# A change to a kernel

A Trainium2 kernel in raw Bass. Each change is traced through the code before it is run; then its result is given, and at the end why.

## The inputs

From the reference program:

~~~python
kernel_name = 'mk_adaln_d1_jaxref_r4_516c7d'
~~~

The reference program's inputs, by name, type and shape:

~~~text
L0_attn_x: float32 [2, 1024, 512]
L0_attn_W_K: float32 [16, 128, 512]
L0_attn_W_Q: float32 [16, 128, 512]
L0_attn_W_V: float32 [16, 128, 512]
L0_attn_W_O: float32 [512, 2048]
L0_ffn_Wg: float32 [512, 8]
L0_ffn_bg: float32 [8]
L0_ffn_Wgate: float32 [6, 512, 256]
L0_ffn_bgate: float32 [6, 256]
L0_ffn_Wup: float32 [6, 512, 256]
L0_ffn_bup: float32 [6, 256]
L0_ffn_Wdown: float32 [6, 256, 512]
L0_ffn_bdown: float32 [6, 512]
L0_ffn_Ws_up: float32 [512, 512]
L0_ffn_bs_up: float32 [512]
L0_ffn_Ws_down: float32 [512, 512]
L0_ffn_bs_down: float32 [512]
L0_c: float32 [2, 512]
L0_wmod: float32 [512, 3072]
~~~

## The kernel

This version passes the check below. Parts that the changes do not touch are left out, as marked.

~~~python
from contextlib import ExitStack
import concourse.bass as bass
from concourse import mybir
F32 = mybir.dt.float32
F32R = mybir.dt.float32r
ACT = mybir.ActivationFunctionType
ALU = mybir.AluOpType
AX = mybir.AxisListType
P = 128
EPS = 1e-5
MASKED = -1e10
def block_kernel(nc, x_in, w_attn, w_mod, c_T, w_router, b_router, w_routed, w_shared_up, w_shared_down,
                 b_shared_up, b_down, out):
    B, S, D = x_in.shape
    H = w_attn.shape[0]
    DC = D // P
    QT = S // P
    NT = B * QT
    W = 512
    NG = S // W
    TG = B * NG
    TPG = W // P
# ... lines 23 to 26 left out
    HC = w_shared_down.shape[2] // D
    HID = HC * P
    SCALE = float(P) ** -0.5
    TOPK = NR
    y_dram = nc.dram_tensor("y_scratch", (B, S, D), F32, kind="Internal").ap()
    x2_dram = nc.dram_tensor("x2_scratch", (B, S, D), F32, kind="Internal").ap()
    def tiles(dram, group):
        b, g = divmod(group, NG)
        return dram[b, g * W:(g + 1) * W, :].rearrange("(t p) d -> p t d", p=P)
# ... lines 36 to 38 left out
    with ExitStack() as ctx:
        def sb(name, shape, dt, c=ctx):
            return c.enter_context(nc.sbuf_tensor(name, shape, dt))
        def sem(name):
            return ctx.enter_context(nc.semaphore(name))
# ... lines 44 to 51 left out
        sc_wide = sb("sc_wide", [P, DC * B, P], F32)
        NLN = 2 * TG
        st = sb("st", [P, NLN, TPG, 6], F32)
# ... lines 55 to 60 stand in the diff
        w_gd[1] = [sb(f"w_gd_{part}1", [P, 2, HC * D], F32R) for part in ("hi", "lo")]
        attn = ExitStack()
        hT_hi = sb("hT_hi", [P, DC, S], F32R, attn)
        hT_lo = sb("hT_lo", [P, DC, S], F32R, attn)
        with ExitStack() as ln:
            x_sb = sb("x_sb", [P, NG, TPG, D], F32, ln)
        def qk(par):
            return [sb(f"{name}{par}", [P, S], F32R, attn) for name in ("q_hi", "q_lo", "k_hi", "k_lo")]
        def values_sb(par):
            return [sb(f"{name}{par}", [P, QT, P], F32R, attn) for name in ("v_hi", "v_lo")]
        qk_even = qk(0)
        vT = sb("vT", [P, NG, W], F32, attn)
        wqkv_raw = sb("wqkv_raw", [P, 2, 3, DC, P], F32, attn)
# ... lines 74 to 82 stand in the diff
        z_hi = sb("z_hi", [P, S], F32R, attn)
        z_lo = sb("z_lo", [P, S], F32R, attn)
        with ExitStack() as mod:
            wmod = sb("wmod", [P, 3, DC, D], F32, mod)
            mod_rows = sb("mod_rows", [B, 2, D], F32, mod)
        pT_hi = [sb(f"pT_hi{g}", [P, 4 * (g + 1), W], F32R, attn) for g in range(NG)]
        pT_lo = [sb(f"pT_lo{g}", [P, 4 * (g + 1), W], F32R, attn) for g in range(NG)]
        ga_row = sb("ga_row", [P, B, D], F32, attn)
        nmax = sb("nmax", [P, QT], F32, attn)
        rsum = sb("rsum", [P, 2, QT], F32, attn)
        rinv = sb("rinv", [P, 2, QT], F32, attn)
        attn.close()
# ... lines 95 to 101 stand in the diff
        route_tmp = xb[:, 0].rearrange("p t d -> p (t d)")
        wf_land = sb("wf_land", [P, 3 * HC * D + 2 * HC], F32)
        wf_raw = wf_land[:, 0:3 * HC * D].rearrange("p (a f) -> p a f", a=3)
        bgu_raw = wf_land[:, 3 * HC * D:].rearrange("p (a c) -> p a c", a=2)
        wr_raw = sb("wr_raw", [P, DC, E], F32)
        wr_hi = sb("wr_hi", [P, DC, E], F32R)
        wr_lo = sb("wr_lo", [P, DC, E], F32R)
        br = sb("br", [E, 1], F32)
        bsu = sb("bsu", [P, NSH, HC], F32)
# ... lines 111 to 120 stand in the diff
        with ExitStack() as gates:
            gateT = sb("gateT", [E, TG, W], F32, gates)
        wT = sb("wT", [3 * NB, TG, W], F32R)
        gb_row = sb("gb_row", [P, B, D], F32)
        bd_raw = sb("bd_raw", [3 * NB, D], F32)
        bd = sb("bd", [3 * NB, D], F32R)
# ... lines 127 to 136 left out
        ps_s = [ps(f"ps_s{k}", [P, 2, W]) for k in range(2)]
        ps_t = [ps(f"ps_t{k}", [P, W]) for k in range(2)]
        ps_g = [ps(f"ps_g{k}", [P, W]) for k in range(2)]
# ... lines 140 to 147 left out
        def score_pieces(i):
            return (1, P * (i + 1)) if P * (i + 1) <= W else (2, P * (i + 1) // 2)
# ... lines 150 to 167 left out
        x_loaded = [sem(f"x_loaded{g}") for g in range(NG)]
        ln_stat = sem("ln_stat")
        ln_agg = sem("ln_agg")
# ... lines 171 to 176 stand in the diff
        ln_hi = sem("ln_hi")
        ln_hi_odd = sem("ln_hi_odd")
        rows_done = sem("rows_done")
# ... lines 180 to 186 left out
        wo_split = sem("wo_split")
# ... lines 188 to 201 left out
        pv_done = sem("pv_done")
        z_hi_done = sem("z_hi_done")
        z_lo_done = sem("z_lo_done")
        rinv_ready = sem("rinv_ready")
        wo_done = sem("wo_done")
        acc_done = sem("acc_done")
# ... lines 208 to 214 stand in the diff
        x2_ready = sem("x2_ready")
        x2_stored = sem("x2_stored")
        wr_rounded = sem("wr_rounded")
        wr_split = sem("wr_split")
        wf_loaded = sem("wf_loaded")
        gd_rounded = sem("gd_rounded")
        gd_split = sem("gd_split")
        up_rounded = sem("up_rounded")
# ... lines 223 to 249 left out
        UNITS = H
        ATT = B * UNITS
        @block.sync
        def _(sp):
            sp.dma_start(cT[:, :, :], c_T).then_inc(cT_loaded, 16)
            mod_v = w_mod.rearrange("(k p) n -> p k n", p=P)
            def load_mod(v, dst):
                sp.dma_start(dst, mod_v[:, :, v * D:(v + 1) * D]).then_inc(wmod_loaded[v], 16)
            def load_x(b):
                for g in range(NG):
                    sp.dma_start(x_sb[:, g], tiles(x_in, NG * b + g)).then_inc(x_loaded[g], 16)
            def load_qkv(head, par):
                sp.dma_start(wqkv_raw[:, par].rearrange("p k c n -> p (k c n)"),
                             w_attn[bass.ds(head, 1), :, 0:3 * D].rearrange("o p n -> p (o n)")) \
                  .then_inc(wqkv_loaded[par], 16)
            def load_wo(head, par):
                sp.dma_start(wo_raw[:, par], w_attn[bass.ds(head, 1), :, 3 * D:4 * D].rearrange("o p n -> p (o n)")) \
                  .then_inc(wo_loaded[par], 16)
            def stream(U, head_qkv, head_wo, par):
# ... lines 269 to 271 left out
                if head_wo is not None:
                    sp.wait_ge(wo_split, U + 1)
                    load_wo(head_wo, par)
            load_mod(0, wmod[:, 0])
            sp.dma_start(x_sb[:, 0], tiles(x_in, 0)).then_inc(x_loaded[0], 16)
            load_mod(1, wmod[:, 1])
            for g in range(1, NG):
                sp.dma_start(x_sb[:, g], tiles(x_in, g)).then_inc(x_loaded[g], 16)
# ... lines 280 to 285 left out
            for b in range(B):
                u0 = b * UNITS
                with sp.Fori(0, UNITS // 2 - 2) as it:
# ... lines 289 to 291 left out
                stream(u0 + UNITS - 4, UNITS - 1, UNITS - 2, 0)
                stream(u0 + UNITS - 3, 0 if more else None, UNITS - 1, 1)
                if more:
                    stream(u0 + UNITS - 2, 1, 0, 0)
                    sp.wait_ge(score_done, QT * (u0 + UNITS - 1))
                    load_x(b + 1)
                    stream(u0 + UNITS - 1, 2, 1, 1)
                else:
                    sp.wait_ge(proj_done, 6 * ATT)
                    sp.wait_ge(vtr_done, 2 * ATT)
                    sp.wait_ge(score_done, QT * (ATT - 1))
# ... lines 303 to 310 stand in the diff
                        sp.dma_start(tiles(y_dram, NG * b + g), acc[:, TPG * g:TPG * (g + 1), :]) \
                          .then_inc(y_stored, 16)
            def load_shared(m):
# ... lines 314 to 316 left out
            sp.dma_start(wr_raw[:, :, :], w_router).then_inc(small_loaded, 16)
            sp.dma_start(br[:, :], b_router).then_inc(small_loaded, 16)
            sp.dma_start(bsu[:, :, :], b_shared_up).then_inc(small_loaded, 16)
            load_mod(5, wmod2[:, 2])
# ... lines 321 to 330 stand in the diff
                if tg == 0:
                    sp.wait_ge(y_ready, NT)
                    for part in range(3):
                        sp.dma_start(bd_raw[part * NB:(part + 1) * NB, :], b_down).then_inc(bd_loaded, 16)
                if tg == 1:
                    sp.wait_ge(gd_split, 1)
                    load_shared(1)
            sp.wait_ge(gd_split, NSH)
            with sp.Fori(0, NR) as n:
                sp.wait_ge(up_split, n + 1)
                sp.dma_start(wf_land[:, :], w_routed[bass.ds(n, 1)].rearrange("o p f -> p (o f)")) \
                  .then_inc(wf_loaded, 32)
            sp.wait_ge(x2_stored, 16 * TG)
            sp.wait_ge(down_done, NT * (NM - 1))
            for tg in range(2):
                sp.dma_start(x2b[:, tg % 2], tiles(x2_dram, tg)).then_inc(x2b_loaded[tg % 2], 16)
            for tg in range(TG):
                halves = 2 if tg == TG - 1 else 1
                for half in range(halves):
# ... lines 350 to 352 left out
                    sp.dma_start(tiles(out, tg)[:, n * half:n * (half + 1), :], F[:, t:t + n, :]) \
                      .then_inc(out_stored, 16)
                if tg + 2 < TG:
                    sp.dma_start(x2b[:, tg % 2], tiles(x2_dram, tg + 2)).then_inc(x2b_loaded[tg % 2], 16)
            sp.wait_ge(out_stored, 16 * (TG + 1))
        @block.gpsimd
        def _(pool):
# ... lines 360 to 374 left out
            pool.wait_ge(const_done, 4)
            nc.gpsimd.affine_select(out=rest_rows[:, :], in_=rest_rows[:, :], compare_op=ALU.is_ge, fill=0.0,
                                    base=2 * NB - 1, pattern=[[-1, 1]], channel_multiplier=-1) \
# ... lines 378 to 388 stand in the diff
                        pool.wait_ge(wqkv_loaded[par], 16 * loads)
                    if after_all:
                        pool.wait_ge(proj_done, 6 * unit)
                    elif not first:
# ... lines 393 to 395 left out
                    nc.gpsimd.tensor_tensor(wqkv_lo[:, k], wqkv_raw[:, par, k], wqkv_hi[:, k].bitcast(F32),
                                            ALU.subtract).then_inc(wqkv_split, 1)
            def split_wo(unit, par, loads, first=False):
# ... lines 399 to 401 left out
                round_to(wo_hi[:, None, :], wo_raw[:, par:par + 1]).then_inc(wo_rounded, 1)
                pool.wait_ge(wo_rounded, unit + 1)
                nc.gpsimd.tensor_tensor(wo_lo[:, :], wo_raw[:, par], wo_hi[:, :].bitcast(F32),
                                        ALU.subtract).then_inc(wo_split, 1)
            half = UNITS // 2
            for b in range(B):
                u0 = b * UNITS
# ... lines 409 to 412 left out
                nc.gpsimd.memset(acc[:, :, :], 0.0).then_inc(acc_zeroed, 1)
# ... lines 414 to 417 left out
                    split_wo(u0 + 1 + 2 * it, 1, b * half + it + 1)
                    split_qkv(u0 + 3 + 2 * it, 1, b * half + it + 2)
                    split_wo(u0 + 2 + 2 * it, 0, b * half + it + 2)
# ... lines 421 to 440 stand in the diff
            nc.gpsimd.tensor_tensor(wr_lo[:, :, :], wr_raw[:, :, :], wr_hi[:, :, :].bitcast(F32),
                                    ALU.subtract).then_inc(wr_split, 1)
            def split_slice(m, par):
# ... lines 444 to 447 left out
                nc.gpsimd.tensor_tensor(lo[:, :, :], wf_raw[:, 0:2], hi[:, :, :].bitcast(F32), ALU.subtract) \
                  .then_inc(gd_split, 1)
            def split_up(n, par):
# ... lines 451 to 454 left out
                pool.wait_ge(gd_split, n + NSH + 1)
                nc.gpsimd.tensor_tensor(lo[:, :, :], wf_raw[:, 2:3], hi[:, :, :].bitcast(F32), ALU.subtract) \
# ... lines 457 to 465 stand in the diff
            with pool.Fori(0, NR // 2) as it:
                for par in range(2):
# ... lines 468 to 472 left out
        def _(act):
            nc_act = nc.scalar
            act.wait_ge(cT_loaded, 16)
            nc_act.activation(sc[:, :, :], cT[:, :, :], ACT.Exp, scale=-1.0).then_inc(silu_exp, 1)
# ... lines 477 to 482 stand in the diff
                    bank = banks[dc % len(banks)]
                    nc_act.activation(bank, bank, ACT.Identity, bias=mod_cols[:, vec * DC + dc, b:b + 1],
                                      scale=mod_cols[:, (vec + 1) * DC + dc, b:b + 1]).then_inc(ln_affine, 1)
                    if dc % 2 == 0:
                        act.wait_ge(ln_affine, DC * G + dc + 1)
                        nc_act.activation(dst_hi[:, dc, col:col + W], bank, ACT.Copy).then_inc(ln_hi, 1)
            def proj_hi(unit, par, k, banks=[ps_g[n][:, :] for n in PROJ_BANK], order=range(6)):
# ... lines 490 to 492 left out
                if k < 4:
                    dst = (q_hi, k_hi)[k // 2][par]
                    nc_act.activation(dst[:, g * W:(g + 1) * W], bank, ACT.Copy,
                                      scale=SCALE if k < 2 else 1.0).then_inc(qk_hi_done, 1)
                else:
                    nc_act.activation(vT[:, g, :], bank, ACT.Copy).then_inc(vT_copied, 1)
            def v_round(unit, par, g, bank):
                act.wait_ge(vtr_done, 2 * unit + g + 1)
                nc_act.activation(v_hi[par][:, 4 * g:4 * g + 4, :], bank.rearrange("p (j h) -> p j h", h=P),
                                  ACT.Copy).then_inc(v_hi_done, 1)
            def softmax_exp(unit, par, i):
                act.wait_ge(rowmax, QT * unit + i + 1)
                pieces, n = score_pieces(i)
                nc_act.activation(probs[:, i % 2, 0:pieces * n].rearrange("p (a n) -> p a n", n=n),
                                  ps_s[i % 2][:, 0:pieces, 0:n], ACT.Exp, bias=nmax[:, i:i + 1],
                                  accum_out=rsum[:, par, i:i + 1]).then_inc(exp_done, 1)
            def p_round(unit, i):
                for k in range(FIRST_PG[i], FIRST_PG[i + 1]):
                    _, j, n = P_GROUPS[k]
                    act.wait_ge(pT_done, NPG * unit + k + 1)
                    nc_act.activation(p_block(pT_hi, i, j, n), p_bank(k, n), ACT.Copy).then_inc(p_hi_done, 1)
            def z_round(unit, g):
                act.wait_ge(pv_done, 2 * unit + g + 1)
                nc_act.activation(z_hi[:, g * W:(g + 1) * W], ps_g[PV_BANK[g]][:, :], ACT.Copy) \
                      .then_inc(z_hi_done, 1)
            def slot(U, par, has_prev=True, has_next=True, also=lambda i: None):
                nxt = lambda k: proj_hi(U + 1, 1 - par, k) if has_next else None
                softmax_exp(U, par, 0)
                softmax_exp(U, par, 1)
                nxt(0)
                p_round(U, 0)
                softmax_exp(U, par, 2)
                if has_prev:
                    z_round(U - 1, 1)
                nxt(1)
                p_round(U, 1)
                softmax_exp(U, par, 3)
                nxt(2)
                p_round(U, 2)
                softmax_exp(U, par, 4)
                nxt(3)
                p_round(U, 3)
                also(3)
                softmax_exp(U, par, 5)
                nxt(4)
                p_round(U, 4)
                also(4)
# ... lines 540 to 545 stand in the diff
                softmax_exp(U, par, 7)
                p_round(U, 6)
                also(6)
# ... lines 549 to 560 stand in the diff
                if b == 0:
                    layer_norm_sd(0)
                    for n in range(2):
                        act.wait_ge(rows_done, n + 1)
                        nc_act.activation(mod_rows[:, n, :], ps_g[n][0:B, :], ACT.Copy).then_inc(rows_copied, 1)
                    act.wait_ge(mod_read, 1)
                    layer_norm_sd(1)
                    layer_norm_out(0, hT_hi, 0, LN_BANKS[0], 0, 0)
                for g in range(1, NG):
                    layer_norm_out(NG * b + g, hT_hi, g * W, LN_BANKS[g], 0, b)
                for k in FIRST_ORDER:
                    proj_hi(u0, 0, k, FIRST_PROJ, FIRST_ORDER)
                for g in range(NG):
                    v_round(u0, 0, g, ps_t[g])
                slot(u0, 0, has_prev=False)
# ... lines 576 to 585 stand in the diff
                act.wait_ge(gate_done, HC * step + c + 1)
                if not first:
                    act.wait_ge(hid_lo_done, HC * step - HC + c + 1)
                nc_act.activation(hid[:, c, :], ps_gu[c][0], ACT.Silu, bias=bias(c)).then_inc(silu_done, 1)
            def hidden_hi(step, tg, shared=False):
                for c in range(HC):
                    if shared:
                        act.wait_ge(silu_done, HC * step + c + 1)
# ... lines 594 to 603 stand in the diff
                for c in range(HC):
# ... lines 605 to 613 stand in the diff
            def copy_mixT(tg):
                act.wait_ge(mixT_done, tg + 1)
                nc_act.activation(wT[:, tg, :], ps_gu[tg % 2][1][0:3 * NB, :], ACT.Copy).then_inc(mixT_read, 1)
            for m in range(1, NSH):
                for tg in range(TG):
                    if m == 1 and tg == 0:
                        act.wait_ge(route_shift, 1)
                        nc_act.activation(sel[:, :, :], gs[:, :, :], ACT.Exp).then_inc(route_exp, 1)
                    for c in range(HC):
# ... lines 623 to 627 left out
            with act.Fori(0, NR // 2) as it:
                for par in range(2):
                    n = 2 * it + par
                    act.wait_ge(bgu_ready, n + 1)
                    for tg in range(TG):
                        for c in range(HC):
# ... lines 634 to 636 left out
        def _(dve):
# ... lines 638 to 643 left out
            v.tensor_tensor(sc[:, :, :], sc[:, :, :], cT[:, :, :], ALU.mult).then_inc(silu_step, 1)
# ... lines 645 to 649 left out
            def layer_norm_stats(G, src):
                for t in range(TPG):
                    v.bn_stats(st[:, G, t], src[:, t]).then_inc(ln_stat, 1)
                for t in range(TPG):
                    dve.wait_ge(ln_stat, TPG * G + t + 1)
                    v.bn_aggr(mv[:, G, t], st[:, G, t]).then_inc(ln_agg, 1)
                dve.wait_ge(ln_agg, TPG * (G + 1))
                v.tensor_scalar_add(sd[:, G], mv[:, G, :, 1], EPS).then_inc(ln_var, 1)
# ... lines 658 to 666 stand in the diff
            def layer_norm_rest(G, dst_hi, dst_lo, col, banks, chunks=range(DC)):
                for dc in chunks:
                    if dc % 2 == 0:
                        dve.wait_ge(ln_hi, (DC * G + dc) // 2 + 1)
                    else:
                        dve.wait_ge(ln_affine, DC * G + dc + 1)
                        v.tensor_copy(dst_hi[:, dc, col:col + W], banks[dc % len(banks)]).then_inc(ln_hi_odd, 1)
                        dve.wait_ge(ln_hi_odd, (DC * G + dc) // 2 + 1)
                    v.tensor_tensor(dst_lo[:, dc, col:col + W], banks[dc % len(banks)],
                                    dst_hi[:, dc, col:col + W].bitcast(F32), ALU.subtract).then_inc(ln_lo, 1)
# ... lines 677 to 683 left out
            def gate_row(n, dst, bank, count):
                dve.wait_ge(mod_done, count)
                v.tensor_scalar(dst, bank, 0.0, 2.0, ALU.is_ge, ALU.mult).then_inc(gate_step, 1)
                dve.wait_ge(gate_step, 3 * n + 1)
                v.tensor_scalar_add(dst, dst, -1.0).then_inc(gate_step, 1)
                dve.wait_ge(gate_step, 3 * n + 2)
                v.tensor_tensor(bank, bank, dst, ALU.mult).then_inc(gate_step, 1)
                dve.wait_ge(gate_step, 3 * n + 3)
                v.scalar_tensor_tensor(out=dst, in0=bank, scalar=0.25, in1=dst, op0=ALU.max, op1=ALU.mult) \
                 .then_inc(mod_read, 1)
            def proj_lo(unit, par, k, banks=[ps_g[n][:, :] for n in PROJ_BANK], order=range(4)):
# ... lines 695 to 697 left out
                cols = slice((k % NG) * W, (k % NG + 1) * W)
                hi, lo = ((q_hi, q_lo), (k_hi, k_lo))[k // 2]
                v.scalar_tensor_tensor(out=lo[par][:, cols], in0=banks[k],
                                       scalar=SCALE if k < 2 else 1.0, in1=hi[par][:, cols].bitcast(F32),
                                       op0=ALU.mult, op1=ALU.subtract).then_inc(qk_lo_done, 1)
            def v_rest(unit, par, g, bank):
                dve.wait_ge(v_hi_done, 2 * unit + g + 1)
                rows = slice(4 * g, 4 * g + 4)
                v.tensor_tensor(v_lo[par][:, rows, :], bank.rearrange("p (j h) -> p j h", h=P),
                                v_hi[par][:, rows, :].bitcast(F32), ALU.subtract).then_inc(v_lo_done, 1)
# ... lines 708 to 717 left out
            def p_rest(unit, i):
                for k in range(FIRST_PG[i], FIRST_PG[i + 1]):
                    _, j, n = P_GROUPS[k]
                    dve.wait_ge(p_hi_done, NPG * unit + k + 1)
                    v.tensor_tensor(p_block(pT_lo, i, j, n), p_bank(k, n), p_block(pT_hi, i, j, n).bitcast(F32),
                                    ALU.subtract).then_inc(p_lo_done, 1)
            def z_rest(unit, par, g):
                dve.wait_ge(z_hi_done, 2 * unit + g + 1)
                cols = slice(g * W, (g + 1) * W)
                v.tensor_tensor(z_lo[:, cols], ps_g[PV_BANK[g]][:, :], z_hi[:, cols].bitcast(F32),
                                ALU.subtract).then_inc(z_lo_done, 1)
# ... lines 729 to 731 left out
            def add_out(unit, par, t):
                dve.wait_ge(wo_done, QT * unit + t + 1)
                dve.wait_ge(rinv_ready, 2 * unit + t // TPG + 1)
                v.scalar_tensor_tensor(out=acc[:, t], in0=ps_g[WO_BANK[t]][:, :], scalar=rinv[:, par, t:t + 1],
                                       in1=acc[:, t], op0=ALU.mult, op1=ALU.add).then_inc(acc_done, 1)
            def slot(U, par, has_prev=True, has_next=True, also=lambda i: None):
                nxt = lambda k: proj_lo(U + 1, 1 - par, k) if has_next else None
                prev = lambda t: add_out(U - 1, 1 - par, t) if has_prev else None
                row_max(U, 1)
                nxt(0)
                p_rest(U, 0)
                also(0)
                row_max(U, 2)
                if has_prev:
                    z_rest(U - 1, 1 - par, 1)
                nxt(1)
                prev(4)
                p_rest(U, 1)
                also(1)
                row_max(U, 3)
                prev(5)
                nxt(2)
                prev(6)
                p_rest(U, 2)
                also(2)
                row_max(U, 4)
                prev(7)
                nxt(3)
                p_rest(U, 3)
                also(3)
                row_max(U, 5)
                p_rest(U, 4)
                also(4)
                row_max(U, 6)
                z_rest(U, par, 0)
                p_rest(U, 5)
                also(5)
                row_max(U, 7)
                if has_next:
                    v_rest(U + 1, 1 - par, 0, ps_t[0])
                add_out(U, par, 0)
                add_out(U, par, 1)
                p_rest(U, 6)
                also(6)
                add_out(U, par, 2)
                if has_next:
                    v_rest(U + 1, 1 - par, 1, ps_t[1])
                    row_max(U + 1, 0)
                add_out(U, par, 3)
                p_rest(U, 7)
                also(7)
            def stats_x2(tg):
                dve.wait_ge(x2_ready, tg + 1)
                layer_norm_stats(TG + tg, y_of[tg])
            def ahead(b):
                def also(i):
                    if b + 1 < B:
                        if i in (1, 2):
                            dve.wait_ge(x_loaded[i - 1], 16 * (b + 2))
                            layer_norm_stats(NG * (b + 1) + i - 1, x_sb[:, i - 1])
                        if i in (4, 5):
                            layer_norm_rstd(NG * (b + 1) + i - 4)
# ... lines 794 to 803 stand in the diff
                if b == 0:
                    for g in range(NG):
                        dve.wait_ge(x_loaded[g], 16)
                        layer_norm_stats(g, x_sb[:, g])
                        if g == 0:
                            layer_norm_apply(g, x_sb[:, g], x_sb[:, g])
                    modulation_columns((0, 1), 1, ps_t[0][:, :])
                    for g in range(1, NG):
                        layer_norm_apply(g, x_sb[:, g], x_sb[:, g])
                    layer_norm_rest(0, hT_hi, hT_lo, 0, LN_BANKS[0])
                for g in range(1, NG):
                    layer_norm_rest(NG * b + g, hT_hi, hT_lo, g * W, LN_BANKS[g])
                if b > 0:
                    last = QT * u0 - QT
                    for t in range(QT):
                        dve.wait_ge(acc_done, last + t + 1)
                        v.tensor_tensor(acc[:, t], acc[:, t], ga_row[:, b - 1], ALU.mult).then_inc(y_ready, 1)
# ... lines 821 to 830 left out
                slot(u0, 0, has_prev=False)
                with dve.Fori(0, UNITS // 2 - 1) as it:
                    slot(u0 + 1 + 2 * it, 1)
                    slot(u0 + 2 + 2 * it, 0)
                slot(u0 + UNITS - 1, 1, has_next=False, also=ahead(b))
                if b + 1 < B:
                    layer_norm_rest(NG * (b + 1), hT_hi, hT_lo, 0, LN_BANKS[0])
                z_rest(u0 + UNITS - 1, 1, 1)
                for t in range(TPG, QT):
                    add_out(u0 + UNITS - 1, 1, t)
            def normalise_rest(tg):
                layer_norm_rest(TG + tg, h2_hi, h2_lo, tg * W, LN2_BANKS[min(tg, 1)])
            def hidden(step, tg, par=None):
                if par is not None:
                    for c in range(HC):
                        dve.wait_ge(up_done, HC * step - HC * TG * NSH + c + 1)
                        dve.wait_ge(silu_done, HC * step + c + 1)
                        v.scalar_tensor_tensor(out=hid[:, c, :], in0=ps_gu[c][1],
                                               scalar=bgu[par][:, 1, c:c + 1],
                                               in1=hid[:, c, :], op0=ALU.add, op1=ALU.mult) \
                         .then_inc(hidden_ready, 1)
                for c in range(HC):
                    dve.wait_ge(hid_hi_done, HC * step + c + 1)
                    v.tensor_tensor(hid_lo[tg % 2][:, c, :], hid[:, c, :], hid_hi[tg % 2][:, c, :].bitcast(F32),
                                    ALU.subtract).then_inc(hid_lo_done, 1)
            def add_down(m, tg, col=None):
                for k in range(TPG):
# ... lines 858 to 865 left out
                    else:
                        dve.wait_ge(F_added, NT * m - NT + t + 1)
                        v.scalar_tensor_tensor(out=F[:, t], in0=ps_d[k][:, :],
                                               scalar=mix[:, t, bass.ds(col, 1)], in1=F[:, t],
                                               op0=ALU.mult, op1=ALU.add).then_inc(F_added, 1)
            def split_biases():
# ... lines 872 to 875 left out
                v.scalar_tensor_tensor(out=bd_raw[:, :], in0=bd[:, :].bitcast(F32), scalar=rest_rows[0:3 * NB, :],
                                       in1=bd_raw[:, :], op0=ALU.mult, op1=ALU.add).then_inc(bd_step, 1)
                dve.wait_ge(bd_step, 2)
                v.tensor_copy(bd[:, :], bd_raw[:, :]).then_inc(bd_step, 1)
            def route():
# ... lines 881 to 892 left out
                v.tensor_tensor(eq, eq, tril[:, None, :, :].to_broadcast([P, NT, E, E]), ALU.mult) \
# ... lines 894 to 903 left out
                v.tensor_tensor(gs[:, :, :], gs[:, :, :], gm[:, :, None].to_broadcast([P, NT, E]), ALU.subtract) \
# ... lines 905 to 908 left out
                v.tensor_tensor(rank[:, :, :], rank[:, :, :], sel[:, :, :], ALU.mult).then_inc(route_step, 1)
# ... lines 910 to 915 left out
                v.tensor_tensor(mix[:, :, 1:1 + NR], rank[:, :, 0:NR], ginv[:, :, None].to_broadcast([P, NT, NR]),
                                ALU.mult).then_inc(mix_ready, 1)
                dve.wait_ge(mix_ready, 2)
                for part in range(2):
                    v.tensor_copy(mix3[:, :, part * NB:(part + 1) * NB], mix[:, :, :]).then_inc(mix3_step, 1)
# ... lines 921 to 931 stand in the diff
                    normalise_rest(tg + 1)
                if tg + 2 < TG:
                    stats_x2(tg + 2)
                hidden(tg, tg)
                if tg + 2 < TG:
                    layer_norm_rstd(TG + tg + 2)
# ... lines 938 to 942 left out
                        split_biases()
                    add_down(0, tg - 1)
            dve.wait_ge(gateT_back, 1)
            v.tensor_copy(gs[:, :, :], ps_d[0][:, 0:NT * E].rearrange("p (t e) -> p t e", e=E)) \
             .then_inc(route_step, 1)
            route()
            dve.wait_ge(x2_stored, 16 * NG)
            for step in range(TG, NSH * TG):
                if step == NSH * TG - 1:
                    for k in range(TPG):
                        t = NT - TPG + k
                        dve.wait_ge(bias_done, k + 1)
# ... lines 955 to 958 left out
            def finish(tg):
                dve.wait_ge(x2b_loaded[tg % 2], 16 * (tg // 2 + 1))
                for t in range(TPG * tg, TPG * (tg + 1)):
                    dve.wait_ge(F_added, NT * (NM - 1) + t + 1)
                    v.tensor_tensor(F[:, t], F[:, t], gb_row[:, tg // NG], ALU.mult).then_inc(F_scaled, 1)
# ... lines 964 to 988 left out
        def _(pe):
# ... lines 990 to 1010 left out
            def layer_norm_transpose(G, src, banks, used, chunks=range(DC)):
                for dc in chunks:
                    used(dc)
                    for t in range(TPG):
                        if dc == 0:
                            pe.wait_ge(xn_ready, TPG * G + t + 1)
                        last = nc.tensor.transpose(banks[dc % len(banks)][:, t * P:(t + 1) * P],
                                                   src[:, t, dc * P:(dc + 1) * P], ident[:, :])
                    last.then_inc(lnT_done, 1)
            def project(unit, par, k, banks=[ps_g[n][:, :] for n in PROJ_BANK]):
                g = k % NG
                pe.wait_ge(wqkv_split, 3 * unit + k // 2 + 1)
                for dc in range(DC):
                    last = product(banks[k], (wqkv_hi[:, k // 2, dc], wqkv_lo[:, k // 2, dc]),
                                   [h[:, dc, g * W:(g + 1) * W] for h in (hT_hi, hT_lo)], dc == 0, dc == DC - 1)
# ... lines 1026 to 1050 left out
            def values(unit, par, g):
# ... lines 1052 to 1059 left out
                last.then_inc(pv_done, 1)
            def out_proj(unit, t):
                if t == 0:
                    pe.wait_ge(wo_split, unit + 1)
# ... lines 1064 to 1083 left out
            def slot(U, par, has_prev=True, has_next=True, also=None):
# ... lines 1085 to 1220 left out
            def normalised_T(b, g):
                G = NG * b + g
                def used(dc):
# ... lines 1224 to 1231 left out
                    elif dc >= 2:
                        pe.wait_ge(ln_lo, DC * (G - 1) + dc - 1)
# ... lines 1234 to 1238 left out
            for b in range(B):
# ... lines 1240 to 1257 left out
                slot(u0, 0, has_prev=False)
                with pe.Fori(0, UNITS // 2 - 1) as it:
                    slot(u0 + 1 + 2 * it, 1)
                    slot(u0 + 2 + 2 * it, 0)
                last = u0 + UNITS - 1
                slot(last, 1, has_next=False, also=None if b + 1 < B else experts_mod)
# ... lines 1264 to 1276 left out
            def gate_chunk(step, par, tg, c, shared=False, first=False):
                for k in range(1 if shared else 2):
                    if not first:
                        pe.wait_ge((silu_done, hid_lo_done)[k], HC * step - HC + c + 1)
                    hi, lo = (w_gd, w_up)[k][par]
                    for dc in range(DC):
                        at = dc * HID + c * P
                        last = product(ps_gu[c][k], (hi[:, 0, at:at + P], lo[:, 0, at:at + P]),
                                       [h[:, dc, tg * W:(tg + 1) * W] for h in (h2_hi, h2_lo)],
                                       dc == 0, dc == DC - 1)
                    last.then_inc((gate_done, up_done)[k], 1)
            def gates_up(step, m, par, tg, shared=False):
                if tg == 0:
                    pe.wait_ge(gd_split, m + 1)
                    if not shared:
                        pe.wait_ge(up_split, m - NSH + 2)
                for c in range(HC):
                    gate_chunk(step, par, tg, c, shared)
            def down(step, m, par, tg, biases=False):
                pe.wait_ge(hid_lo_done, HC * step + HC)
                for k in range(TPG):
# ... lines 1298 to 1307 left out
                    for c in range(HC):
                        last = product(ps_d[k][:, :], [h[tg % 2][:, c, k * P:(k + 1) * P] for h in (hid_hi, hid_lo)],
                                       [w[:, 1, c * D:(c + 1) * D] for w in w_gd[par]],
                                       c == 0, c == HC - 1 and not biases)
# ... lines 1312 to 1314 left out
            def normalised2_T(tg, chunks):
                def used(dc):
                    if tg == 0:
                        if dc == 0:
                            score_read(ATT - 1, QT - 1)
                    elif tg == 1 and dc < 2:
                        pe.wait_ge(ln_lo, DC * (TG + tg - 1) + 2 * dc + 2)
                    else:
                        pe.wait_ge(ln_lo, DC * (TG + tg) + dc - 1)
                layer_norm_transpose(TG + tg, xb[:, tg % 2], LN2_BANKS[min(tg, 1)], used, chunks)
            def router(tg):
                if tg == 0:
                    pe.wait_ge(wr_split, 1)
                    p_read(ATT - 1, NPG - 1)
                elif tg > 1:
                    pe.wait_ge(F_added, TPG * (tg - 2) + tg + 1)
                for dc in range(DC):
# ... lines 1332 to 1341 stand in the diff
                    if tg + 1 < TG:
                        normalised2_T(tg + 1, range(DC // HC * c, DC // HC * (c + 1)))
                    if c == 0:
                        pe.wait_ge(ln_lo, DC * (TG + tg + 1))
                    gate_chunk(tg, 0, tg, c, shared=True, first=(tg == 0))
                if tg == 2:
                    pe.wait_ge(mod_read, 2 + 2 * B)
                router(tg)
                if tg > 0:
# ... lines 1351 to 1396 left out
def kernel(**inputs):
# ... lines 1398 to 1401 left out
    H, Dh, D = a["attn_W_Q"].shape
    DC = D // P
    NR, _, HID = a["ffn_Wgate"].shape
    HC = HID // P
# ... lines 1406 to 1412 left out
    arrays = {
        "x_in": a["attn_x"],
        "w_attn": np.concatenate([head_major(a["attn_W_Q"]), head_major(a["attn_W_K"]), head_major(a["attn_W_V"]),
                                  a["attn_W_O"].T.reshape(H, P, D)], axis=2),
# ... lines 1417 to 1420 left out
        "w_routed": np.concatenate([chunked(a["ffn_Wgate"]), chunked(a["ffn_Wdown"]), chunked(a["ffn_Wup"]),
                                    np.stack([a["ffn_bgate"], a["ffn_bup"]], 1).reshape(NR, 2 * HC, P)
# ... lines 1423 to 1435 left out
~~~

## The check

Each version is built for the chip and then run in the instruction-level simulator with its race detector on. The run must end, and the outputs must be finite and agree with the reference within bounds. A version can fail by a data race, a semaphore race, a deadlock, NaN or inf, wrong values, a read of memory that it has not written, or a refusal by the build. The simulator fills memory that was never written with NaN and refuses most reads of bytes that still belong to an earlier tile. The race detector takes semaphore waits and drains, with what follows from them, as order. Queue order serves between TensorE's matmuls and transposes, except in the row-tile case below; on another engine it does not order a compute instruction's write after an earlier compute instruction's read, whatever the distance. It also counts as data races, when nothing orders them, two engines on one PSUM bank and 32-partition quadrant, reads included; two matmuls from different row tiles of one tiling mode into one bank and quadrant; and two Pool instructions in which different Q7 cores both read or both write the same 16 partitions, the cores being counted from each operand's start partition. A wait on an engine's compute instruction covers its earlier compute instructions. Most reads of SBUF or PSUM bytes last written under another tensor's name are refused, padding included.

## Change 1, to the kernel above

~~~diff
--- before.py
+++ after.py
@@ -55,6 +55,7 @@
         mv = sb("mv", [P, NLN, TPG, 2], F32)
         sd = sb("sd", [P, NLN, TPG], F32)
         rstd = sb("rstd", [P, NLN, TPG], F32)
+        shift = sb("shift", [P, NLN, TPG], F32)
         w_gd = [None, None]
         with ExitStack() as y:
             acc = sb("acc", [P, QT, D], F32, y)
@@ -74,9 +75,9 @@
         wqkv_hi = sb("wqkv_hi", [P, 3, DC, P], F32R, attn)
         wqkv_lo = sb("wqkv_lo", [P, 3, DC, P], F32R, attn)
         v_even = values_sb(0)
+        wo_raw = sb("wo_raw", [P, 2, D], F32, attn)
         q_hi, q_lo, k_hi, k_lo = zip(qk_even, qk(1))
         v_hi, v_lo = zip(v_even, values_sb(1))
-        wo_raw = sb("wo_raw", [P, 2, D], F32, attn)
         wo_hi = sb("wo_hi", [P, D], F32R, attn)
         wo_lo = sb("wo_lo", [P, D], F32R, attn)
         probs = sb("probs", [P, 2, S], F32, attn)
@@ -95,7 +96,7 @@
         F = sb("F", [P, NT, D], F32)
         wmod2 = F[:, 0:3 * DC].rearrange("p (v k) d -> p v k d", k=DC)
         yb = F[:, 3 * TPG:4 * TPG]
-        y_of = [yb] * NG + [acc[:, TPG * g:TPG * (g + 1)] for g in range(NG)]
+        y_of = [yb, None] + [acc[:, TPG * g:TPG * (g + 1)] for g in range(NG)]
         with ExitStack() as ln:
             xb = sb("xb", [P, 2, TPG, D], F32, ln)
         w_up = [[sb(f"w_up_{part}{par}", [P, 1, HC * D], F32R) for part in ("hi", "lo")] for par in range(2)]
@@ -111,10 +112,15 @@
         with ExitStack() as end:
             x2b = sb("x2b", [P, 2, TPG, D], F32, end)
         w_gd[0] = [sb(f"w_gd_{part}0", [P, 2, HC * D], F32R) for part in ("hi", "lo")]
+        with ExitStack() as y:
+            y_of[1] = sb("y_b1", [P, TPG, D], F32, y)[:, :, :]
+        hid_hi, hid_lo = [None, None], [None, None]
+        hid_hi[1] = sb("hid_hi1", [P, HC, W], F32R)
+        hid_lo[1] = sb("hid_lo1", [P, HC, W], F32R)
         h2_hi = sb("h2_hi", [P, DC, B * S], F32R)
         h2_lo = sb("h2_lo", [P, DC, B * S], F32R)
-        hid_hi = [sb(f"hid_hi{par}", [P, HC, W], F32R) for par in range(2)]
-        hid_lo = [sb(f"hid_lo{par}", [P, HC, W], F32R) for par in range(2)]
+        hid_hi[0] = sb("hid_hi0", [P, HC, W], F32R)
+        hid_lo[0] = sb("hid_lo0", [P, HC, W], F32R)
         hid = sb("hid", [P, HC, W], F32)
         bgu = [sb(f"bgu{par}", [P, 2, HC], F32) for par in range(2)]
         NB = 1 + NR
@@ -171,6 +177,7 @@
         ln_var = sem("ln_var")
         ln_sd = sem("ln_sd")
         ln_rstd = sem("ln_rstd")
+        ln_shift = sem("ln_shift")
         xn_ready = sem("xn_ready")
         lnT_done = sem("lnT_done")
         ln_affine = sem("ln_affine")
@@ -208,7 +215,7 @@
         y_ready = sem("y_ready")
         y_stored = sem("y_stored")
         xb_loaded = [sem(f"xb_loaded{k}") for k in range(2)]
-        yb_loaded = sem("yb_loaded")
+        yb_loaded = [sem(f"yb_loaded{k}") for k in range(NG)]
         small_loaded = sem("small_loaded")
         bd_loaded = sem("bd_loaded")
         x2b_loaded = [sem(f"x2b_loaded{k}") for k in range(2)]
@@ -303,8 +310,11 @@
                     load_mod(3, wmod2[:, 0])
                     load_mod(4, wmod2[:, 1])
                     sp.dma_start(xb[:, 0], tiles(x_in, 0)).then_inc(xb_loaded[0], 16)
-                    sp.dma_start(yb, tiles(y_dram, 0)).then_inc(yb_loaded, 16)
+                    sp.dma_start(yb, tiles(y_dram, 0)).then_inc(yb_loaded[0], 16)
                     sp.dma_start(xb[:, 1], tiles(x_in, 1)).then_inc(xb_loaded[1], 16)
+                    sp.wait_ge(pv_done, 2 * (ATT - 1))
+                    sp.wait_ge(wo_split, ATT - 1)
+                    sp.dma_start(y_of[1], tiles(y_dram, 1)).then_inc(yb_loaded[1], 16)
                 if more:
                     for g in range(NG):
                         sp.wait_ge(y_ready, QT * b + TPG * (g + 1))
@@ -321,10 +331,6 @@
             for tg in range(TG):
                 sp.wait_ge(x2_ready, tg + 1)
                 sp.dma_start(tiles(x2_dram, tg), y_of[tg]).then_inc(x2_stored, 16)
-                if tg + 1 < NG:
-                    sp.wait_ge(x2_stored, 16 * (tg + 1))
-                    sp.wait_ge(xn_ready, TPG * (TG + tg + 1))
-                    sp.dma_start(yb, tiles(y_dram, tg + 1)).then_inc(yb_loaded, 16)
                 if tg + 2 < TG:
                     sp.wait_ge(lnT_done, DC * (TG + tg + 1))
                     sp.dma_start(xb[:, tg % 2], tiles(x_in, tg + 2)).then_inc(xb_loaded[tg % 2], 16)
@@ -378,11 +384,6 @@
               .then_inc(const_done, 1)
             def round_to(hi, raw):
                 return nc.gpsimd.tensor_tensor(hi, raw, ones.to_broadcast(list(raw.shape)), ALU.mult)
-            def layer_norm_apply(G, src, dst):
-                pool.wait_ge(ln_rstd, G + 1)
-                for t in range(TPG):
-                    nc.gpsimd.tensor_scalar(dst[:, t], src[:, t], mv[:, G, t, 0:1], rstd[:, G, t:t + 1],
-                                            ALU.subtract, ALU.mult).then_inc(xn_ready, 1)
             def split_qkv(unit, par, loads, first=False, after_all=False):
                 for k in range(3):
                     if k == 0:
@@ -421,20 +422,15 @@
                 if b + 1 < B:
                     split_qkv(u0 + UNITS, 0, (b + 1) * half + 1)
                 split_wo(u0 + UNITS - 1, 1, (b + 1) * half)
-                if b + 1 < B:
-                    for g in range(NG):
-                        layer_norm_apply(NG * (b + 1) + g, x_sb[:, g], x_sb[:, g])
             def add_x(tg):
                 pool.wait_ge(xb_loaded[tg % 2], 16 * (tg // 2 + 1))
                 if tg < NG:
-                    pool.wait_ge(yb_loaded, 16 * (tg + 1))
+                    pool.wait_ge(yb_loaded[tg], 16)
                 else:
                     pool.wait_ge(y_ready, TPG * (tg + 1))
                 nc.gpsimd.tensor_tensor(y_of[tg], y_of[tg], xb[:, tg % 2], ALU.add).then_inc(x2_ready, 1)
-            def add_and_apply(tg):
+            for tg in range(NG):
                 add_x(tg)
-                layer_norm_apply(TG + tg, y_of[tg], xb[:, tg % 2])
-            add_and_apply(0)
             pool.wait_ge(small_loaded, 16 * 3)
             round_to(wr_hi[:, :, :], wr_raw[:, :, :]).then_inc(wr_rounded, 1)
             pool.wait_ge(wr_rounded, 1)
@@ -457,9 +453,10 @@
                   .then_inc(up_split, 1)
             pool.wait_ge(pv_done, 2 * (ATT - 1))
             split_slice(0, 0)
-            for tg in range(1, TG):
-                add_and_apply(tg)
+            for tg in range(NG, TG):
+                add_x(tg)
             pool.wait_ge(x2_stored, 16 * TG)
+            pool.wait_ge(xn_ready, NLN * TPG)
             split_slice(1, 1)
             nc.gpsimd.memset(ones, 1.0).then_inc(up_split, 1)
             pool.wait_ge(mix_ready, 2)
@@ -477,6 +474,11 @@
             def layer_norm_sd(G):
                 act.wait_ge(ln_var, G + 1)
                 nc_act.activation(sd[:, G], sd[:, G], ACT.Sqrt).then_inc(ln_sd, 1)
+            def layer_norm_apply(G, src, dst):
+                act.wait_ge(ln_shift, G + 1)
+                for t in range(TPG):
+                    nc_act.activation(dst[:, t], src[:, t], ACT.Identity, bias=shift[:, G, t:t + 1],
+                                      scale=rstd[:, G, t:t + 1]).then_inc(xn_ready, 1)
             def layer_norm_out(G, dst_hi, col, banks, vec, b, chunks=range(DC)):
                 for dc in chunks:
                     act.wait_ge(lnT_done, DC * G + dc + 1)
@@ -540,6 +542,7 @@
                 softmax_exp(U, par, 6)
                 z_round(U, 0)
                 p_round(U, 5)
+                also(5)
                 nxt(5)
                 if has_next:
                     v_round(U + 1, 1 - par, 0, ps_t[0])
@@ -549,12 +552,13 @@
                 if has_next:
                     v_round(U + 1, 1 - par, 1, ps_t[1])
                 p_round(U, 7)
-            def next_sd(b):
+            def ahead(b):
                 def also(i):
-                    if b + 1 < B and i in (3, 4):
-                        layer_norm_sd(NG * (b + 1) + i - 3)
-                    elif b + 1 == B and i == 6:
-                        layer_norm_sd(TG)
+                    if b + 1 < B:
+                        if i in (3, 4):
+                            layer_norm_sd(NG * (b + 1) + i - 3)
+                        if i in (5, 6):
+                            layer_norm_apply(NG * (b + 1) + i - 5, x_sb[:, i - 5], x_sb[:, i - 5])
                 return also
             for b in range(B):
                 u0 = b * UNITS
@@ -576,10 +580,13 @@
                 with act.Fori(0, UNITS // 2 - 1) as it:
                     slot(u0 + 1 + 2 * it, 1)
                     slot(u0 + 2 + 2 * it, 0)
-                slot(u0 + UNITS - 1, 1, has_next=False, also=next_sd(b))
+                slot(u0 + UNITS - 1, 1, has_next=False, also=ahead(b))
                 if b + 1 < B:
                     layer_norm_out(NG * (b + 1), hT_hi, 0, LN_BANKS[0], 0, b + 1)
                 z_round(u0 + UNITS - 1, 1)
+            def prepare(tg):
+                layer_norm_sd(TG + tg)
+                layer_norm_apply(TG + tg, y_of[tg], xb[:, tg % 2])
             def normalise(tg, chunks):
                 layer_norm_out(TG + tg, h2_hi, tg * W, LN2_BANKS[min(tg, 1)], 2, tg // NG, chunks)
             def silu(step, c, bias, first=False):
@@ -594,10 +601,11 @@
                     else:
                         act.wait_ge(hidden_ready, HC * step - HC * TG * NSH + c + 1)
                     nc_act.activation(hid_hi[tg % 2][:, c, :], hid[:, c, :], ACT.Copy).then_inc(hid_hi_done, 1)
+            prepare(0)
             act.wait_ge(mod_read, 2 + B)
             act.wait_ge(acc_done, QT * ATT)
             normalise(0, range(DC))
-            layer_norm_sd(TG + 1)
+            prepare(1)
             act.wait_ge(small_loaded, 16 * 3)
             act.wait_ge(y_ready, NT)
             for tg in range(TG):
@@ -605,9 +613,11 @@
                     if tg + 1 < TG:
                         normalise(tg + 1, range(DC // HC * c, DC // HC * (c + 1)))
                     silu(tg, c, lambda c: bsu[:, 0, c:c + 1], first=(tg == 0))
+                if tg == 1:
+                    act.wait_ge(x2_stored, 16 * NG)
                 hidden_hi(tg, tg, shared=True)
                 if tg + 2 < TG:
-                    layer_norm_sd(TG + tg + 2)
+                    prepare(tg + 2)
                 act.wait_ge(router_done, tg + 1)
                 nc_act.activation(gateT[:, tg, :], ps_d[tg][0:E, :], ACT.Identity, bias=br[:, 0:1]) \
                       .then_inc(gateT_ready, 1)
@@ -658,9 +668,11 @@
             def layer_norm_rstd(G):
                 dve.wait_ge(ln_sd, G + 1)
                 v.reciprocal(rstd[:, G], sd[:, G]).then_inc(ln_rstd, 1)
+                dve.wait_ge(ln_rstd, G + 1)
+                v.scalar_tensor_tensor(out=shift[:, G], in0=mv[:, G, :, 0], scalar=-1.0, in1=rstd[:, G],
+                                       op0=ALU.mult, op1=ALU.mult).then_inc(ln_shift, 1)
             def layer_norm_apply(G, src, dst):
                 layer_norm_rstd(G)
-                dve.wait_ge(ln_rstd, G + 1)
                 for t in range(TPG):
                     v.tensor_scalar(dst[:, t], src[:, t], mv[:, G, t, 0:1], rstd[:, G, t:t + 1],
                                     ALU.subtract, ALU.mult).then_inc(xn_ready, 1)
@@ -794,10 +806,8 @@
                     else:
                         if i == 4:
                             modulation_columns((2, 3), 2 + B, ps_g[0][:, :])
-                        if i == 6:
+                        if i == 7:
                             stats_x2(0)
-                        if i == 7:
-                            layer_norm_rstd(TG)
                 return also
             for b in range(B):
                 u0 = b * UNITS
@@ -921,11 +931,12 @@
                 dve.wait_ge(mix3_step, 2)
                 v.tensor_tensor(mix3[:, :, 2 * NB:3 * NB], mix[:, :, :], mix3[:, :, 0:NB].bitcast(F32),
                                 ALU.subtract).then_inc(mix3_step, 1)
+            layer_norm_rstd(TG)
+            stats_x2(1)
             normalise_rest(0)
             for t in range(QT):
                 dve.wait_ge(acc_done, QT * (ATT - 1) + t + 1)
                 v.tensor_tensor(acc[:, t], acc[:, t], ga_row[:, B - 1], ALU.mult).then_inc(y_ready, 1)
-            stats_x2(1)
             layer_norm_rstd(TG + 1)
             for tg in range(TG):
                 if tg + 1 < TG:
@@ -1332,10 +1343,10 @@
                     last = product(ps_d[tg][0:E, :], (wr_hi[:, dc], wr_lo[:, dc]),
                                    [h[:, dc, tg * W:(tg + 1) * W] for h in (h2_hi, h2_lo)], dc == 0, dc == DC - 1)
                 last.then_inc(router_done, 1)
-            normalised2_T(0, range(DC))
             out_read(ATT - 1, QT - 1)
             for b in range(B):
                 mod_row(5, b, wmod2[:, 2], ps_g[b][:, :])
+            normalised2_T(0, range(DC))
             pe.wait_ge(gd_split, 1)
             for tg in range(TG):
                 for c in range(HC):
~~~

### Trace

1. Hunks in order.
- SBUF: `shift` (8·4·4 = 128 B) is new. `wo_raw` moves ahead of `qk(1)`. `y_of[1]` becomes `y_b1`, whose bytes pass to `hid_hi1`/`hid_lo1`; `hid_*0` stays after h2.
- Semaphores: `ln_shift`; `yb_loaded` becomes two.
- SP: loads `y_of[1]` behind `pv_done` and `wo_split`; the yb reload goes.
- Pool: `layer_norm_apply` goes; add_x(0), add_x(1), later 2 and 3; new wait `xn_ready >= NLN*TPG`.
- ACT: apply through Identity, `also(5)`, `ahead`, `prepare`, an `x2_stored` wait at tg 1.
- DVE: `shift` computed; `stats_x2(0)` at i = 7; `layer_norm_rstd(TG)` and `stats_x2(1)` moved.
- PE: row 5 before `normalised2_T(0)`.

2. Sizes. The shapes fit D=512, S=1024, B=2, HC=2: TG=4, QT=8, TPG=4, NLN=8. From the attn base in KiB: hT 0-32, x_sb/qk_even 32-48, vT 48-52, wqkv_raw 52-64, wqkv_hi/lo 64-76, v_even 76-84, wo_raw 84-88, qk(1) 88-104, v odd 104-112, wo_hi/lo to 116, probs to 124, z to 132, pT to 180. Later names: F 0-32 (yb is 24-32), xb/w_up 32-48, wf_land 48-60, small router tensors (about 0.5), w_gd[0] about 60.5-76.5, y_b1 about 76.5-84.5, h2 about 84.5-148.5, hid_*0 to 156.5. The peak grows by 128 B; allocations before attn are partly left out, so the total cannot be formed.

3. Does the y_b1 load overwrite live bytes? It covers v_even and a little of `wo_raw[:, 0]`. `sp.wait_ge(pv_done, 2 * (ATT - 1))` finishes PV for the even unit ATT-2, the last reader of v_even. `sp.wait_ge(wo_split, ATT - 1)` finishes split_wo(ATT-2), the last reader of parity 0. Parity 1, from 86, is reached only if the small tensors exceed 2 KiB; they take 48·E bytes plus a few. Both waits are met during the last slot by engines that need nothing further from SP.

4. Is y_dram group 1 stored by then? Pool's `memset(acc)` for b=1 overwrites what both stores read; the wait ahead of it is left out. SP later waits on Pool's `wo_split`, so that order reaches the load.

5. Who reuses y_b1? ACT writes hid_hi[1] first, in hidden_hi(1), behind `act.wait_ge(x2_stored, 16 * NG)`. Store 1 reads y_b1. ACT's own read in prepare(1) is ordered by xn_ready, the PE transposes of G=5, and ACT's lnT_done waits in normalise(1). DVE statistics precede ln_shift 6. DVE writes hid_lo[1] after hid_hi_done. Both hid tiles are written in full before they are read.

6. Can 32 on x2_stored come from store 2 instead of store 1? Store 2 is issued at x2_ready 3, after `lnT_done >= 24`, and no printed line waits for store 1 in between. The Trainium skill's DMA page warns that two DMAs in flight on one semaphore can fill each other's count. Store 1 goes out at x2_ready 2 with the rest of the group's work before store 2, so overlap is unlikely in time. DVE waits for the same count. This remains open as a small risk.

7. New ACT arithmetic. `shift` = (mean·-1)·rstd, then Identity gives rstd·x − mean·rstd, the same value. Both pointer operands are [P,1] fp32, legal for ScalarE. DVE reads `rstd` after `dve.wait_ge(ln_rstd, G + 1)`, now inside layer_norm_rstd, which also serves DVE's own apply. `mv` was waited through ln_agg.

8. xn_ready changes writers: DVE adds 8 for G=0,1; ACT adds from G=2 after ln_shift 3, which follows those DVE instructions. Every threshold stays unique. layer_norm_rstd runs for G=0..7 in order, so `ln_shift >= G+1` is exact.

9. Boundary b=0 to 1. ACT: sd(2) at i=3, sd(3) at 4, apply(2) at 5, apply(3) at 6. DVE: stats at 1 and 2, rstd(2) at 4, rstd(3) at 5. ACT also(5) needs DVE also(4), which needs p_round(4) and ln_sd 3, both earlier on ACT. ACT also(6) needs DVE also(5), behind z_rest(U,0) and p_rest(5); z_round(U,0) and p_round(5) are earlier on ACT. No cycle. The in-place x_sb write follows the DVE reads through ln_shift, and the load through DVE's x_loaded wait.

10. Tail. DVE also(7) waits x2_ready 1: Pool add_x(0) needs xb_loaded[0] and yb_loaded[0], issued after score_done, with no DVE tail work. ACT prepare(0): sd(4) after ln_var 5; DVE finishes add_out, then rstd(4) gives ln_shift 5. DVE stats_x2(1) needs add_x(1) only. ACT normalise(0), then prepare(1): ln_var 6 exists, ln_shift 6 comes after normalise_rest(0) and the y multiplications, neither of which needs prepare(1).

11. Loop trips. tg=0: DVE stats_x2(2), hidden(0), rstd(6); ACT hidden_hi(0), then prepare(2): sd 7, shift 7. PE asks for xn_ready 28 at tg=1 only. tg=1: SP has store 1 issued before ACT's wait matters, since SP's tg=0 trip needs lnT_done 20 and y_ready 16. prepare(3) gives xn_ready 32. tg=2 and 3 have no prepare. The loop closes.

12. acc turns into w_gd[1]. ACT reads acc in prepare(2) and prepare(3); Pool waits `x2_stored, 16 * TG` and `xn_ready, NLN * TPG` = 32 before split_slice(1, 1). DVE reads precede ln_shift. PE needs gd_split 2 only after its loop.

13. xb: ACT writes xb[tg%2] after add_x read it (x2_ready, DVE, ln_shift). SP reloads after lnT_done 20 or 24. w_up is split after mix_ready, behind all transposes. yb is no longer reloaded; F[12:16] is written after DVE's x2_stored wait.

14. Removed Pool waits on ln_rstd. Does Pool writing wr_hi over wqkv_raw still follow its own split reads? add_x waits xb_loaded, issued after `proj_done, 6 * ATT`, for which PE waited every wqkv_split. Ordered.

15. PE row 5 moved. It writes ps_g[b] after `out_read(ATT - 1, QT - 1)`, still ahead of it. LN2_BANKS[0] is defined in left-out lines; four unguarded chunks after only `score_read` fit the four ps_s banks. `load_mod(5, ...)` is issued before SP's first x2_ready wait, so PE does not hang on it. The mod_done order is unchanged.

16. Weighing. No certain fault appears. The riskiest new access is hid_hi1 over y_b1, closed by `act.wait_ge(x2_stored, 16 * NG)`, with the shared store count as the remaining doubt. The forecast is a pass.

Verdict before the run: it passes the check (chance of passing: 82 in 100).

### Result

The version failed with a semaphore race.

~~~text
SemaphoreRace: Activation (I-1559) waits for semaphore $171 x2_stored >= 32, which can be met by SP (I-225) (incremented it to 32) and also by SP (I-225) (incremented it to 32), SP (I-234) (incremented it to 64): on hardware the wait may pass after either.
~~~

## Trying a fix

Step 6 left this open: `x2_stored >= 32` on Activation should mean I-225, likely store 1, yet I-234, likely store 3 by its count 64, can help fill it. Stores from `tg == NG` must follow the first two completions. One SP wait there also covers DVE's equal wait.

~~~diff
--- before.py
+++ after.py
@@ -331,4 +331,6 @@
             for tg in range(TG):
                 sp.wait_ge(x2_ready, tg + 1)
+                if tg == NG:
+                    sp.wait_ge(x2_stored, 16 * NG)
                 sp.dma_start(tiles(x2_dram, tg), y_of[tg]).then_inc(x2_stored, 16)
                 if tg + 2 < TG:
~~~

When SP waits for 32, only stores 0 and 1 have been issued, so only their full counts can meet it. Stores 2 and 3 then come after the increments that Activation and DVE count, whichever wait runs first. The wait cannot deadlock, since both stores are already issued and need nothing later from SP. No space or count changes. What remains is a second fault hidden behind the first, in the moved buffers or in left-out lines; a pass is likely. Chance of passing: 84 in 100.

The patched version passed the check.

The pass confirms that the shared count was the fault and that one SP wait orders it for Activation and DVE; the patched version was not run on a chip. It cures the fault and gives up the overlap of store 2 with store 1. "Stores from `tg == NG` must follow" is too strong: a semaphore for each store would serve too. "Likely store 1" and "likely store 3" are readings from the counts.

## Why change 1 failed

The check's rule decides the case: an increment that a wait did not count is safe when it is ordered after the wait, or after the increments that the wait counted. Before the change `hid_hi[1]` did not lie over the source of a store, so Activation needed no wait on one. The change puts it over `y_b1`, and no printed line orders store 2 after Activation's wait or after store 1's increments.

A chip could be harmed. The Trainium skill's DMA page has in-flight DMAs on a shared semaphore filling each other's count, so `hid_hi[1]` could overwrite `y_b1` while store 1 still reads it, putting wrong rows in `x2_dram`.

The trace in hindsight. Step 6 found the mechanism: "Can 32 on x2_stored come from store 2 instead of store 1?" It saw no ordering wait and cited the DMA page's warning, then called overlap "unlikely in time" and kept it as "a small risk". Elapsed time orders nothing, and the check reports the missing order however rarely it would show.

Step 5 rests the reuse of `y_b1` on `act.wait_ge(x2_stored, 16 * NG)`, which step 6 puts in doubt. Step 16 calls the reuse closed by that wait while keeping the shared count as a doubt, and its "No certain fault appears" is false.

Step 13 relies on DVE's wait for 32 to protect `F[12:16]`. The message names only Activation's wait. In the patched version that count identifies stores 0 and 1, because stores 2 and 3 are issued only after stores 0 and 1 have completed.

To carry over. When a wait for at least a count uses a semaphore that several instructions raise, check that every increment it does not count is ordered after that wait or after the increments it counts. If one is not and it can fill the count in place of another, the count alone does not show which of them finished.
